# A change to a kernel

A Trainium2 kernel in Tile for eight cores. Each change is traced through the code before it is run; then its result is given, and at the end why.

## The inputs

From the reference program:

~~~python
kernel_name = 'mk_decoder_preln_d1_seqx_r4_df42ec'
~~~

The reference program's inputs, by name, type and shape, before any split over the cores:

~~~text
x: bfloat16 [32, 128, 256]
ctx_1024: bfloat16 [32, 128, 256]
L0_attn_Wq: bfloat16 [256, 256]
L0_attn_Wk: bfloat16 [256, 256]
L0_attn_Wv: bfloat16 [256, 256]
L0_attn_Wo: bfloat16 [256, 256]
L0_xattn_Wi_w: bfloat16 [8, 768]
L0_xattn_Wi_b: bfloat16 [8]
L0_xattn_Wf_w: bfloat16 [8, 768]
L0_xattn_Wf_b: bfloat16 [8]
L0_xattn_gn_w: bfloat16 [256]
L0_xattn_gn_b: bfloat16 [256]
L0_ffn_router_w: bfloat16 [256, 16]
L0_ffn_router_b: bfloat16 [16]
L0_ffn_w1: bfloat16 [16, 256, 512]
L0_ffn_b1: bfloat16 [16, 512]
L0_ffn_w2: bfloat16 [16, 512, 256]
L0_ffn_b2: bfloat16 [16, 256]
~~~

## The kernel

This version passes the check below. Lines that stand in the diff are not repeated here, as marked.

~~~python
# ... lines 1 to 3 stand in the diff
from concourse import mybir
BF = mybir.dt.bfloat16
F32 = mybir.dt.float32
ACT = mybir.ActivationFunctionType
OP = mybir.AluOpType
AX = mybir.AxisListType
NB = 4
D = 256
H = 8
HD = 32
E = 16
# ... lines 15 to 20 stand in the diff
def kernel(tc, ins, outs):
    nc = tc.nc
    x, ctx = ins["x"], ins["ctx_1024"]
    out = outs[0]
    with (
# ... lines 26 to 40 stand in the diff
        for i in range(2):
            nc.sync.dma_start(out=wrow[:, i], in_=ins[names[i]][:].rearrange("(g p) d -> p g d", p=128))
        nc.scalar.preload_act_table_set("natural_log_exp_and_others")
# ... lines 44 to 65 stand in the diff
        w2 = wp.tile([128, E, 4, D], BF, name="w2")
        for e in range(0, E, 2):
            nc.sync.dma_start(out=w1[:, e:e + 2], in_=ins["L0_ffn_w1"][e:e + 2].rearrange("e (k p) i -> p e k i", p=128))
            nc.sync.dma_start(out=w2[:, e:e + 2], in_=ins["L0_ffn_w2"][e:e + 2].rearrange("e (k p) i -> p e k i", p=128))
# ... lines 70 to 93 stand in the diff
        nc.gpsimd.tensor_tensor(out=sel1[:], in0=iden3[:, :, 0, :], in1=iden3[:, :, 1, :], op=OP.add)
        nc.gpsimd.tensor_tensor(out=sel1[:], in0=sel1[:], in1=iden3[:, :, 2, :], op=OP.add)
        seln = cp.tile([128, NB, 8], BF, name="seln")
        nc.gpsimd.tensor_scalar(seln[:], sel1[:], -1.0, None, op0=OP.mult)
        pmc = cp.tile([128, 4], F32, name="pmc")
        nc.vector.tensor_reduce(out=pmc[:], in_=iden3[:].rearrange("p b c h -> p c b h"), axis=AX.XY, op=OP.add)
        pm = cp.tile([128, 2], F32, name="pm")
        nc.vector.tensor_scalar(pm[:, 0:1], pmc[:, 0:1], -1.0, None, op0=OP.add)
# ... lines 102 to 108 stand in the diff
                for g in range(2):
# ... lines 110 to 122 stand in the diff
            pt = ptile([128, 2, 128], BF, "pt")
            for k in range(2):
                nc.tensor.transpose(pt[:, k], src[:, k * 128:(k + 1) * 128], ident[:])
# ... lines 126 to 147 stand in the diff
        def ctx_m():
            for q in range(4):
# ... lines 150 to 158 stand in the diff
                in0=ctx_sb[:].rearrange("p b (h d) -> p (b h) d", d=HD),
                in1=vms[:].unsqueeze(2).to_broadcast([128, NB * H, HD]), op=OP.subtract)
        def gate_w():
            for g in range(2):
# ... lines 163 to 176 stand in the diff
                stats(x_sb[:, b, :], mv1[:, b])
            rs = rstd(mv1[:, 2 * p:2 * p + 2, 1], 2, bias=epsT[:], tag="ln1")
            for b in (2 * p, 2 * p + 1):
                nc.vector.tensor_scalar(xn[:, b], x_sb[:, b, :], mv1[:, b, 0:1], rs[:, b % 2:b % 2 + 1], op0=OP.subtract, op1=OP.mult)
        wtrans(0, vcopy)
        wtrans(1, acopy)
        for b in BS:
            transpose2(xn[:, b], xnT[b][:], acopy)
        qks, P, rsum, vts, ots = {}, {}, {}, {}, {}
        for b in BS:
# ... lines 187 to 193 stand in the diff
            ctx_t(b)
        for b in BS:
            z = ptile([128, 2, 128], F32, "z")
# ... lines 197 to 218 stand in the diff
        ctx_v()
        ctx_m()
        for b in BS:
# ... lines 222 to 228 stand in the diff
            for g in range(2):
                nc.tensor.matmul(yy[:], lhsT=ots[b][:, g], rhs=WT[:, 3, g, :], start=(g == 0), stop=(g == 1))
            nc.vector.tensor_tensor(out=x1[:, b], in0=yy[:], in1=x_sb[:, b, :], op=OP.add)
            stats(x1[:, b], mv2[:, b])
        gi = pn.tile([128, 2, 256], F32, tag="n", name="gi")
        for g in range(2):
            for b in BS:
                for c6 in range(2, 6):
                    nc.tensor.matmul(gi[:, g, 0:128], lhsT=gpad[:, g, b, c6, :], rhs=ctxT[:, c6 % 2, b, :], start=(g == 0 and b == 0 and c6 == 2), stop=False)
        for p in range(2):
            rs = rstd(mv2[:, 2 * p:2 * p + 2, 1], 2, bias=epsT[:], tag="ln2")
            for bb in (2 * p, 2 * p + 1):
                nc.vector.tensor_scalar(qn[:, bb], x1[:, bb], mv2[:, bb, 0:1], rs[:, bb % 2:bb % 2 + 1], op0=OP.subtract, op1=OP.mult)
        for b in BS:
            nc.gpsimd.tensor_tensor(out=x1g[:, b], in0=x1[:, b], in1=gnb[:], op=OP.add)
            transpose2(qn[:, b], qnT[b][:], vcopy if b % 2 else acopy)
        for g in (1, 0):
            for b in BS:
                for c6 in range(2):
# ... lines 248 to 290 stand in the diff
            def ep_mm(b, hh):
                ep = ptile([128, 4, 128], F32, "ep")
                nc.tensor.matmul(ep[:], lhsT=ident[:], rhs=cmask[:].unsqueeze(1).to_broadcast([128, 4, 128]), start=True, stop=False)
# ... lines 294 to 307 stand in the diff
                if hh == 0:
                    numt = pn.tile([128, 2, 256], F32, tag="n", name="num")
                    num[b] = numt[:].rearrange("p a b -> p (a b)")[:, 0:H * (HD + 2)].rearrange("p (h d) -> p h d", h=H)
                ct = cts.pop((b, hh))
                for q in range(4):
                    nc.tensor.matmul(num[b][:, hh * 4 + q], lhsT=ct[:, q], rhs=vaug[:, b, hh * 4 + q, :], start=True, stop=True)
                if hh == 1:
                    acopy(numS[:, b], num.pop(b))
            for i in range(len(work) + 3):
                if i < len(work):
                    ep_mm(*work[i])
                if 1 <= i <= len(work):
                    st_mm(*work[i - 1])
                if i >= 3:
                    num_mm(*work[i - 3])
        def norm():
            st = {}
            for p in range(2):
# ... lines 326 to 351 stand in the diff
                nc.vector.tensor_tensor(out=x2[:, 2 * p + 1], in0=t2[:, 1], in1=x1g[:, 2 * p + 1], op=OP.add)
            for p in range(2):
                bs = slice(2 * p, 2 * p + 2)
                for b in (2 * p + 1, 2 * p):
                    stats(x2[:, b], mv3[:, b])
                st[p] = rstd(mv3[:, bs, 1], 2, bias=epsT[:], tag="ln3")
            for b in BS:
                nc.vector.tensor_scalar(hn[:, b], x2[:, b], mv3[:, b, 0:1], st[b // 2][:, b % 2:b % 2 + 1], op0=OP.subtract, op1=OP.mult)
                transpose2(hn[:, b], hnT[:, :, b, :], acopy)
        def router():
            rl = ptile([128, NB, E], F32, "rl")
# ... lines 363 to 422 stand in the diff
                (recv,) = cc.sems
                cc.remote_dma_broadcast_einops(every[h][:], mine, remote_sem=recv, repeat="R p f -> S p R f")
# ... lines 425 to 435 stand in the diff
~~~

## The check

Each version is built for the chip and then run in the instruction-level simulator with its race detector on. The run must end, and the outputs must be finite and agree with the reference within bounds. A version can fail by a data race, a semaphore race, a deadlock, NaN or inf, wrong values, a read of memory that it has not written, or a refusal by the build. The simulator fills memory that was never written with NaN and refuses most reads of bytes that still belong to an earlier tile. Tile gives a tile its slot at its first write; tiles of one tag take their slots in the order in which the code first writes them, while other ready work may be reordered; a deadlock over slots is found when the kernel is built. The race detector takes semaphore waits and drains, with what follows from them, as order. Queue order serves between TensorE's matmuls and transposes, except in the row-tile case below; on another engine it does not order a compute instruction's write after an earlier compute instruction's read, whatever the distance. It also counts as data races, when nothing orders them, two engines on one PSUM bank and 32-partition quadrant, reads included; two matmuls from different row tiles of one tiling mode into one bank and quadrant; and two Pool instructions in which different Q7 cores both read or both write the same 16 partitions, the cores being counted from each operand's start partition. A wait on an engine's compute instruction covers its earlier compute instructions. Most reads of SBUF or PSUM bytes last written under another tensor's name are refused, padding included.

## Change 1, to the kernel above

~~~diff
--- before.py
+++ after.py
@@ -1,3 +1,4 @@
+import contextlib
 import math
 import concourse.bass as bass
 import concourse.tile as tile
@@ -15,6 +16,10 @@
 INNER = 512
 TAU = HD ** 0.5
 NEG = -1.0e30
+CAP = 256
+NS = 1024
+NT = NS // 128
+YW = 2 * CAP + NS
 def input_shard_spec():
     ax = ("core_a", "core_b", "hbm")
     return {"x": (ax, None, None), "ctx_1024": (ax, None, None)}
@@ -26,15 +31,18 @@
         tc.sbuf_pool(name="const", bufs=1) as cp,
         tc.sbuf_pool(name="wts", bufs=1) as wp,
         tc.sbuf_pool(name="keep", bufs=1) as kp,
-        tc.sbuf_pool(name="work", bufs=2) as sp,
-        tc.psum_pool(name="pf", bufs=6) as pf,
+                tc.psum_pool(name="pf", bufs=5) as pf,
         tc.psum_pool(name="pn", bufs=2) as pn,
+        tc.psum_pool(name="pa", bufs=1) as pa,
     ):
+        front = contextlib.ExitStack()
+        fp = front.enter_context(tc.sbuf_pool(name="front", bufs=1))
+        fs = front.enter_context(tc.sbuf_pool(name="fwork", bufs=2))
         def ptile(shape, dt, name):
             return pf.tile(shape, dt, tag="f", name=name)
-        x_sb = kp.tile([128, NB, D], BF, name="x_sb")
-        ctx_sb = kp.tile([128, NB, D], BF, name="ctx_sb")
-        wrow = cp.tile([128, 4, 2, D], BF, name="wrow")
+        x_sb = fp.tile([128, NB, D], BF, name="x_sb")
+        ctx_sb = fp.tile([128, NB, D], BF, name="ctx_sb")
+        wrow = fp.tile([128, 4, 2, D], BF, name="wrow")
         nc.sync.dma_start(out=x_sb[:, 0:2, :], in_=x[0:2].rearrange("b s d -> s b d"))
         names = ["L0_attn_Wq", "L0_attn_Wk", "L0_attn_Wv", "L0_attn_Wo"]
         nc.scalar.dma_start(out=x_sb[:, 2:4, :], in_=x[2:4].rearrange("b s d -> s b d"))
@@ -44,22 +52,23 @@
         nc.scalar.dma_start(out=ctx_sb[:], in_=ctx[:].rearrange("b s d -> s b d"))
         for i in range(2, 4):
             nc.sync.dma_start(out=wrow[:, i], in_=ins[names[i]][:].rearrange("(g p) d -> p g d", p=128))
-        grow = cp.tile([8, 2, 768], BF, name="grow")
+        grow = fp.tile([8, 2, 768], BF, name="grow")
         nc.sync.dma_start(out=grow[:, 0, :], in_=ins["L0_xattn_Wi_w"][:, :])
         nc.sync.dma_start(out=grow[:, 1, :], in_=ins["L0_xattn_Wf_w"][:, :])
         brow8 = cp.tile([2, 8], BF, name="brow8")
         nc.sync.dma_start(out=brow8[0:1], in_=ins["L0_xattn_Wi_b"][:].rearrange("(o h) -> o h", o=1))
         nc.sync.dma_start(out=brow8[1:2], in_=ins["L0_xattn_Wf_b"][:].rearrange("(o h) -> o h", o=1))
-        gnw = cp.tile([128, D], BF, name="gnw")
-        gnb = cp.tile([128, D], BF, name="gnb")
+        gnw = fp.tile([128, D], BF, name="gnw")
+        gnb = fp.tile([128, D], BF, name="gnb")
         nc.sync.dma_start(out=gnb[:], in_=ins["L0_xattn_gn_b"][:].partition_broadcast(128))
         nc.sync.dma_start(out=gnw[:], in_=ins["L0_xattn_gn_w"][:].partition_broadcast(128))
         rb = cp.tile([128, E], BF, name="rb")
         nc.sync.dma_start(out=rb[:], in_=ins["L0_ffn_router_b"][:].partition_broadcast(128))
         rw = cp.tile([128, 2, E], BF, name="rw")
         nc.sync.dma_start(out=rw[:], in_=ins["L0_ffn_router_w"][:].rearrange("(k p) e -> p k e", p=128))
-        b1row = cp.tile([64, 128], BF, name="b1row")
-        nc.sync.dma_start(out=b1row[:], in_=ins["L0_ffn_b1"][:].rearrange("e (m p) -> (e m) p", p=128))
+        b1row = cp.tile([128, 128], BF, name="b1row")
+        nc.gpsimd.memset(b1row[64:128], 0.0)
+        nc.sync.dma_start(out=b1row[0:64], in_=ins["L0_ffn_b1"][:].rearrange("e (m p) -> (e m) p", p=128))
         b2sb = cp.tile([16, D], BF, name="b2sb")
         nc.sync.dma_start(out=b2sb[:], in_=ins["L0_ffn_b2"][:, :])
         w1 = wp.tile([128, E, 2, INNER], BF, name="w1")
@@ -70,24 +79,24 @@
         ident = cp.tile([128, 128], BF, name="ident")
         nc.gpsimd.memset(ident[:], 0.0)
         nc.gpsimd.affine_select(out=ident[:], in_=ident[:], compare_op=OP.not_equal, fill=1.0, base=0, pattern=[[-1, 128]], channel_multiplier=1)
-        bmask = cp.tile([128, 2, 8, 16], BF, name="bmask")
+        bmask = fp.tile([128, 2, 8, 16], BF, name="bmask")
         nc.gpsimd.memset(bmask[:], 0.0)
         nc.gpsimd.affine_select(out=bmask[:], in_=bmask[:], compare_op=OP.is_ge, fill=NEG, base=0, pattern=[[0, 2], [-16, 8], [0, 16]], channel_multiplier=1)
         nc.gpsimd.affine_select(out=bmask[:], in_=bmask[:], compare_op=OP.is_ge, fill=NEG, base=15, pattern=[[0, 2], [16, 8], [0, 16]], channel_multiplier=-1)
         epsT = cp.tile([128, 1], F32, name="epsT")
         nc.vector.memset(epsT[:], 1e-5)
-        ctxM = kp.tile([128, 2, 4, NB, 128], BF, name="ctxM")
-        gpad = cp.tile([128, 2, NB, 6, 128], BF, name="gpad")
+        ctxM = fp.tile([128, 2, 4, NB, 128], BF, name="ctxM")
+        gpad = fp.tile([128, 2, NB, 6, 128], BF, name="gpad")
         nc.gpsimd.memset(gpad[:], 0.0)
         nc.vector.memset(ctxM[:], 0.0)
-        ones = cp.tile([128, 128], F32, name="ones")
+        ones = fp.tile([128, 128], F32, name="ones")
         nc.vector.memset(ones[:], 1.0)
-        identf = cp.tile([128, 128], F32, name="identf")
+        identf = fp.tile([128, 128], F32, name="identf")
         nc.gpsimd.tensor_copy(identf[:], ident[:])
-        cmask = cp.tile([128, 128], BF, name="cmask")
+        cmask = fp.tile([128, 128], BF, name="cmask")
         nc.gpsimd.memset(cmask[:], 0.0)
         nc.gpsimd.affine_select(out=cmask[:], in_=cmask[:], compare_op=OP.is_ge, fill=NEG, base=0, pattern=[[1, 128]], channel_multiplier=-1)
-        iden3 = cp.tile([128, NB, 4, 8], BF, name="iden3")
+        iden3 = fp.tile([128, NB, 4, 8], BF, name="iden3")
         nc.gpsimd.memset(iden3[:], 0.0)
         nc.gpsimd.affine_select(out=iden3[:], in_=iden3[:], compare_op=OP.not_equal, fill=1.0, base=0, pattern=[[-32, NB], [-8, 4], [-1, 8]], channel_multiplier=1)
         sel1 = cp.tile([128, NB, 8], BF, name="sel1")
@@ -102,7 +111,32 @@
         nc.vector.tensor_scalar(pm[:, 1:2], pmc[:, 2:3], -1.0, None, op0=OP.mult)
         brow = cp.tile([2, NB * 4, 8], BF, name="brow")
         nc.gpsimd.tensor_copy(brow[:], brow8[:].unsqueeze(1).to_broadcast([2, NB * 4, 8]))
-        WT = cp.tile([128, 4, 2, D], BF, name="WT")
+        i1 = fp.tile([128, CAP], F32, name="i1")
+        nc.gpsimd.iota(i1[:], pattern=[[1, CAP]], base=1, channel_multiplier=0, allow_small_or_imprecise_dtypes=True)
+        iota1 = cp.tile([128, CAP], BF, name="iota1")
+        nc.gpsimd.tensor_copy(iota1[:], i1[:])
+        iotaS = cp.tile([32, NS], F32, name="iotaS")
+        nc.gpsimd.iota(iotaS[:], pattern=[[1, NS]], base=0, channel_multiplier=0, allow_small_or_imprecise_dtypes=True)
+        slot1 = cp.tile([128, NT], F32, name="slot1")
+        nc.gpsimd.iota(slot1[:], pattern=[[128, NT]], base=1, channel_multiplier=1, allow_small_or_imprecise_dtypes=True)
+        onesB = cp.tile([128, 128], BF, name="onesB")
+        nc.gpsimd.memset(onesB[:], 1.0)
+        triS = cp.tile([128, 128], BF, name="triS")
+        nc.gpsimd.memset(triS[:], 1.0)
+        nc.gpsimd.affine_select(out=triS[:], in_=triS[:], compare_op=OP.is_gt, fill=0.0, base=0, pattern=[[1, 128]], channel_multiplier=-1)
+        rmask = cp.tile([128, NB, E], F32, name="rmask")
+        nc.gpsimd.memset(rmask[:], 1.0)
+        nc.gpsimd.memset(rmask[:, :, 0:1], 0.0)
+        lgx = kp.tile([128, NB, E + 4], F32, name="lgx")
+        nc.gpsimd.memset(lgx[:, :, E:E + 4], -3.0e38)
+        mkx = kp.tile([128, NB, E + 1], BF, name="mkx")
+        wx = kp.tile([128, NB, E + 1], BF, name="wx")
+        gx = kp.tile([128, NB, E + 1], BF, name="gx")
+        for t in (mkx, wx, gx):
+            nc.gpsimd.memset(t[:, :, 0:1], 0.0)
+        tg = kp.tile([128, NB, 3, 32], BF, name="tg")
+        nc.gpsimd.memset(tg[:], 0.0)
+        WT = fp.tile([128, 4, 2, D], BF, name="WT")
         def wtrans(i, eng):
             pt = ptile([128, 2, 2, 128], BF, "pt")
             for kd in range(2):
@@ -110,13 +144,13 @@
                     nc.tensor.transpose(pt[:, kd, g], wrow[:, i, g, kd * 128:(kd + 1) * 128], ident[:])
             eng(WT[:, i].rearrange("p k d -> p (k d)"), pt[:].rearrange("p k g o -> p (k g o)"))
         def rstd(var, n, bias=None, scale=1.0, tag="ln"):
-            ln = sp.tile([128, n], F32, tag=tag + "l", name="ln", bufs=4)
+            ln = fs.tile([128, n], F32, tag=tag + "l", name="ln", bufs=4)
             nc.scalar.activation(ln[:], var, ACT.Ln, bias=(bias if bias is not None else 0.0), scale=scale)
-            rs = sp.tile([128, n], F32, tag=tag + "r", name="rs", bufs=4)
+            rs = fs.tile([128, n], F32, tag=tag + "r", name="rs", bufs=4)
             nc.scalar.activation(rs[:], ln[:], ACT.Exp, scale=-0.5)
             return rs
         def stats(src, mv):
-            st = sp.tile([128, 6], F32, tag="st", name="st", bufs=4)
+            st = fs.tile([128, 6], F32, tag="st", name="st", bufs=4)
             nc.vector.bn_stats(out=st[:], in_=src)
             nc.vector.bn_aggr(out=mv, in_=st[:])
         def transpose2(src, dst, eng):
@@ -126,22 +160,19 @@
             eng(dst, pt[:])
         vcopy = nc.vector.tensor_copy
         acopy = nc.scalar.copy
-        hnT = kp.tile([128, 2, NB, 128], BF, name="hnT")
-        acc = kp.tile([128, NB, D], F32, name="acc")
-        gate = kp.tile([128, NB, E], F32, name="gate")
+        hnT = fp.tile([128, 2, NB, 128], BF, name="hnT")
         obf = kp.tile([128, NB, D], BF, name="obf")
-        x1 = kp.tile([128, NB, D], F32, name="x1")
-        x1g = kp.tile([128, NB, D], F32, name="x1g")
-        xn = kp.tile([128, NB, D], BF, name="xn")
-        qn = kp.tile([128, NB, D], BF, name="qn")
-        xnT = [kp.tile([128, 2, 128], BF, name=f"xnT{b}") for b in range(NB)]
-        qnT = [kp.tile([128, 2, 128], BF, name=f"qnT{b}") for b in range(NB)]
+        x1 = fp.tile([128, NB, D], F32, name="x1")
+        x1g = fp.tile([128, NB, D], F32, name="x1g")
+        xn = fp.tile([128, NB, D], BF, name="xn")
+        qn = fp.tile([128, NB, D], BF, name="qn")
+        xnT = [fp.tile([128, 2, 128], BF, name=f"xnT{b}") for b in range(NB)]
+        qnT = [fp.tile([128, 2, 128], BF, name=f"qnT{b}") for b in range(NB)]
         mv1 = kp.tile([128, NB, 2], F32, name="mv1")
         mv2 = kp.tile([128, NB, 2], F32, name="mv2")
         BS = range(NB)
-        vaug = kp.tile([128, NB, H, HD + 2], BF, name="vaug")
-        ctxT = kp.tile([128, 2, NB, 128], BF, name="ctxT")
-        b1T = cp.tile([128, 64], F32, name="b1T")
+        vaug = fp.tile([128, NB, H, HD + 2], BF, name="vaug")
+        ctxT = fp.tile([128, 2, NB, 128], BF, name="ctxT")
         gbias = cp.tile([128, 2], F32, name="gbias")
         def ctx_t(b):
             transpose2(ctx_sb[:, b], ctxT[:, :, b, :], vcopy if b % 2 else acopy)
@@ -150,9 +181,9 @@
                 (nc.vector if q < 2 else nc.gpsimd).tensor_copy(ctxM[32 * q:32 * q + 32, :, q], ctxT[32 * q:32 * q + 32])
         def ctx_v():
             nc.gpsimd.memset(vaug[:, :, :, HD:HD + 2], 1.0)
-            vm = sp.tile([128, NB * H], F32, name="vm")
+            vm = fs.tile([128, NB * H], F32, name="vm")
             nc.vector.tensor_reduce(out=vm[:], in_=ctx_sb[:].rearrange("p b (h d) -> p (b h) d", d=HD), axis=AX.X, op=OP.add)
-            vms = sp.tile([128, NB * H], F32, name="vms")
+            vms = fs.tile([128, NB * H], F32, name="vms")
             nc.vector.tensor_scalar(vms[:], vm[:], 1.0 / HD, None, op0=OP.mult)
             nc.gpsimd.tensor_tensor(
                 out=vaug[:, :, :, 0:HD].rearrange("p b h d -> p (b h) d"),
@@ -163,14 +194,12 @@
                 pt = ptile([128, 6, 8], BF, "pt")
                 for c6 in range(6):
                     nc.tensor.transpose(pt[:, c6], grow[:, g, c6 * 128:(c6 + 1) * 128], ident[0:8, 0:8])
-                gts8 = sp.tile([128, 6, 8], BF, tag="gts8", name="gts8")
+                gts8 = fs.tile([128, 6, 8], BF, tag="gts8", name="gts8")
                 acopy(gts8[:], pt[:])
                 for b in BS:
                     (vcopy if b % 2 else acopy)(gpad[:, g, b, :, 32 * b:32 * b + 32].rearrange("p c (r h) -> p c r h", h=8), gts8[:].unsqueeze(2).to_broadcast([128, 6, 4, 8]))
             pt = ptile([128, 128], BF, "pt")
-            nc.tensor.transpose(pt[:, 0:64], b1row[:], ident[0:64, 0:64])
             nc.tensor.transpose(pt[:, 64:66], brow[:].rearrange("o a h -> o (a h)"), ident[0:2, 0:2])
-            acopy(b1T[:], pt[:, 0:64])
             acopy(gbias[:], pt[:, 64:66])
         for p in range(2):
             for b in (2 * p, 2 * p + 1):
@@ -187,7 +216,7 @@
             qk = ptile([128, 2, D], F32, "qk")
             for k in range(2):
                 nc.tensor.matmul(qk[:], lhsT=xnT[b][:, k], rhs=WT[:, 0:2, k, :], start=(k == 0), stop=(k == 1))
-            qks[b] = sp.tile([128, 2, D], BF, tag="qks", name="qks", bufs=4)
+            qks[b] = fs.tile([128, 2, D], BF, tag="qks", name="qks", bufs=4)
             (acopy if b % 2 == 0 else vcopy)(qks[b][:], qk[:])
         wtrans(2, vcopy)
         for b in BS:
@@ -197,22 +226,22 @@
             nc.tensor.matmul(z[:], lhsT=ident[:], rhs=bmask[:].rearrange("p g a c -> p g (a c)"), start=True, stop=False)
             for g in range(2):
                 nc.tensor.matmul(z[:, g], lhsT=qks[b][:, 1, g * 128:(g + 1) * 128], rhs=qks[b][:, 0, g * 128:(g + 1) * 128], start=False, stop=(g == 1))
-            nm = sp.tile([128, 2], F32, tag="nm", name="nm", bufs=4)
+            nm = fs.tile([128, 2], F32, tag="nm", name="nm", bufs=4)
             nc.vector.tensor_reduce(out=nm[:], in_=z[:], axis=AX.X, op=OP.max)
-            nms = sp.tile([128, 2], F32, tag="nms", name="nms", bufs=4)
+            nms = fs.tile([128, 2], F32, tag="nms", name="nms", bufs=4)
             nc.vector.tensor_scalar(nms[:], nm[:], -0.25, None, op0=OP.mult)
-            P[b] = sp.tile([128, 2, 128], BF, tag="P", name="P", bufs=4)
-            ssum = sp.tile([128, 2], F32, tag="ssum", name="ssum", bufs=4)
+            P[b] = fs.tile([128, 2, 128], BF, tag="P", name="P", bufs=4)
+            ssum = fs.tile([128, 2], F32, tag="ssum", name="ssum", bufs=4)
             for g in range(2):
                 nc.scalar.activation(P[b][:, g], z[:, g], ACT.Exp, bias=nms[:, g:g + 1], scale=0.25, accum_out=ssum[:, g:g + 1])
-            rsum[b] = sp.tile([128, 2], F32, tag="rsum", name="rsum", bufs=4)
+            rsum[b] = fs.tile([128, 2], F32, tag="rsum", name="rsum", bufs=4)
             nc.vector.reciprocal(rsum[b][:], ssum[:])
         for b in BS:
             vt = ptile([128, 2, 128], F32, "vt")
             for g in range(2):
                 for k in range(2):
                     nc.tensor.matmul(vt[:, g], lhsT=WT[:, 2, k, g * 128:(g + 1) * 128], rhs=xnT[b][:, k], start=(k == 0), stop=(k == 1))
-            vts[b] = sp.tile([128, 2, 128], BF, tag="vts", name="vts", bufs=4)
+            vts[b] = fs.tile([128, 2, 128], BF, tag="vts", name="vts", bufs=4)
             nc.vector.tensor_tensor(out=vts[b][:], in0=vt[:], in1=rsum[b][:].unsqueeze(2).to_broadcast([128, 2, 128]), op=OP.mult)
         wtrans(3, acopy)
         gate_w()
@@ -222,7 +251,7 @@
             ot = ptile([128, 2, 128], F32, "ot")
             for g in range(2):
                 nc.tensor.matmul(ot[:, g], lhsT=P[b][:, g], rhs=vts[b][:, g], start=True, stop=True)
-            ots[b] = sp.tile([128, 2, 128], BF, tag="ots", name="ots", bufs=4)
+            ots[b] = fs.tile([128, 2, 128], BF, tag="ots", name="ots", bufs=4)
             acopy(ots[b][:], ot[:])
         for b in BS:
             yy = ptile([128, D], F32, "yy")
@@ -248,43 +277,43 @@
                     nc.tensor.matmul(gi[:, g, 0:128], lhsT=gpad[:, g, b, c6, :], rhs=qnT[b][:, c6], start=False, stop=(g == 0 and b == NB - 1 and c6 == 1))
         gif, gii = gi[:, 1, 0:128], gi[:, 0, 0:128]
         R = 128
-        fa = sp.tile([R, 128], F32, tag="fa", name="fa", bufs=1)
+        fa = fs.tile([R, 128], F32, tag="fa", name="fa", bufs=1)
         nc.scalar.activation(fa[:], gif, ACT.Abs, bias=gbias[:, 1:2])
         nc.scalar.activation(fa[:], fa[:], ACT.Exp, scale=-1.0)
         nc.scalar.activation(fa[:], fa[:], ACT.Ln, bias=1.0)
-        fm = sp.tile([R, 128], F32, tag="fm", name="fm", bufs=1)
+        fm = fs.tile([R, 128], F32, tag="fm", name="fm", bufs=1)
         nc.vector.tensor_scalar(fm[:], gif, gbias[:, 1:2], 0.0, op0=OP.add, op1=OP.min)
-        ls = sp.tile([R, 128], F32, tag="ls", name="ls", bufs=1)
+        ls = fs.tile([R, 128], F32, tag="ls", name="ls", bufs=1)
         nc.vector.tensor_tensor(out=ls[:], in0=fm[:], in1=fa[:], op=OP.subtract)
-        cs = sp.tile([R, 128], F32, tag="cs", name="cs", bufs=1)
+        cs = fs.tile([R, 128], F32, tag="cs", name="cs", bufs=1)
         nc.vector.tensor_tensor_scan(out=cs[:], data0=ones[:], data1=ls[:], initial=0.0, op0=OP.mult, op1=OP.add)
-        ng = sp.tile([R, 128], F32, tag="ng", name="ng", bufs=1)
+        ng = fs.tile([R, 128], F32, tag="ng", name="ng", bufs=1)
         nc.vector.scalar_tensor_tensor(out=ng[:], in0=cs[:], scalar=gbias[:, 0:1], in1=gii, op0=OP.subtract, op1=OP.subtract)
-        nmx = sp.tile([R, 128], F32, tag="nmx", name="nmx", bufs=1)
+        nmx = fs.tile([R, 128], F32, tag="nmx", name="nmx", bufs=1)
         nc.vector.tensor_tensor_scan(out=nmx[:], data0=ones[:], data1=ng[:], initial=3.0e38, op0=OP.mult, op1=OP.min)
         def split(src, nme, eng):
-            hi = sp.tile([R, 128], BF, tag=nme + "hi", name="hi", bufs=1)
+            hi = fs.tile([R, 128], BF, tag=nme + "hi", name="hi", bufs=1)
             eng.tensor_copy(hi[:], src[:])
-            t = sp.tile([R, 128], F32, tag=nme + "t", name="t", bufs=1)
+            t = fs.tile([R, 128], F32, tag=nme + "t", name="t", bufs=1)
             nc.vector.scalar_tensor_tensor(out=t[:], in0=hi[:], scalar=pm[:, 0:1], in1=src[:], op0=OP.mult, op1=OP.add)
-            u = sp.tile([R, 128], BF, tag=nme + "u", name="u", bufs=1)
+            u = fs.tile([R, 128], BF, tag=nme + "u", name="u", bufs=1)
             eng.tensor_copy(u[:], t[:])
-            s = sp.tile([R, 128], BF, tag=nme + "s", name="s", bufs=1)
+            s = fs.tile([R, 128], BF, tag=nme + "s", name="s", bufs=1)
             nc.vector.scalar_tensor_tensor(out=s[:], in0=u[:], scalar=pm[:, 1:2], in1=t[:], op0=OP.mult, op1=OP.add)
             return s
         gs = split(ng, "g", nc.gpsimd)
         ms = split(nmx, "m", nc.vector)
-        dd = sp.tile([R, 128], F32, tag="dd", name="dd", bufs=1)
+        dd = fs.tile([R, 128], F32, tag="dd", name="dd", bufs=1)
         nc.gpsimd.tensor_tensor(out=dd[:], in0=nmx[:], in1=cs[:], op=OP.subtract)
         dtp = ptile([128, R], F32, "dtp")
         nc.tensor.transpose(dtp[:], dd[:], identf[:])
-        emT = sp.tile([128, NB, 8], F32, tag="em", name="em", bufs=1)
+        emT = fs.tile([128, NB, 8], F32, tag="em", name="em", bufs=1)
         nc.scalar.activation(emT[:], dtp[:].rearrange("p (b c h) -> p b c h", b=NB, c=4)[:, :, 0, :], ACT.Exp)
         nc.gpsimd.tensor_scalar(emT[:], emT[:], TAU, None, op0=OP.mult)
         x2 = kp.tile([128, NB, D], F32, name="x2")
         hn = kp.tile([128, NB, D], BF, name="hn")
         mv3 = kp.tile([128, NB, 2], F32, name="mv3")
-        numS = kp.tile([128, NB, H, HD + 2], F32, name="numS")
+        numS = fp.tile([128, NB, H, HD + 2], F32, name="numS")
         def xa_ep():
             work = [(b, hh) for b in BS for hh in range(2)]
             eps, sts, cts, num = {}, {}, {}, {}
@@ -294,14 +323,14 @@
                 nc.tensor.matmul(ep[:], lhsT=gs[:], rhs=seln[:, b, hh * 4:hh * 4 + 4].unsqueeze(2).to_broadcast([128, 4, 128]), start=False, stop=False)
                 for q in range(4):
                     nc.tensor.matmul(ep[:, q], lhsT=sel1[:, b, hh * 4 + q:hh * 4 + q + 1].to_broadcast([128, 128]), rhs=ms[:], start=False, stop=(q == 3))
-                dm = sp.tile([128, 4, 128], BF, tag="dm", name="dm", bufs=4)
+                dm = fs.tile([128, 4, 128], BF, tag="dm", name="dm", bufs=4)
                 nc.scalar.activation(dm[:], ep[:], ACT.Exp)
                 eps[(b, hh)] = dm
             def st_mm(b, hh):
                 st = ptile([128, 4, 128], F32, "stp")
                 for q in range(4):
                     nc.tensor.matmul(st[:, q], lhsT=ctxM[:, hh, q, b, :], rhs=qnT[b][:, hh], start=True, stop=True)
-                ct = sp.tile([128, 4, 128], BF, tag="ct", name="ct", bufs=4)
+                ct = fs.tile([128, 4, 128], BF, tag="ct", name="ct", bufs=4)
                 nc.vector.tensor_tensor(out=ct[:], in0=st[:], in1=eps.pop((b, hh))[:], op=OP.mult)
                 cts[(b, hh)] = ct
             def num_mm(b, hh):
@@ -326,26 +355,26 @@
                 bs = slice(2 * p, 2 * p + 2)
                 num = numS[:, bs, :, 0:HD]
                 dn = numS[:, bs, :, HD]
-                sq = sp.tile([128, 2, H, HD], F32, tag="sq", name="sq")
+                sq = fs.tile([128, 2, H, HD], F32, tag="sq", name="sq")
                 nc.scalar.activation(sq[:], num, ACT.Square)
-                den = sp.tile([128, 2, H], F32, tag="den", name="den")
+                den = fs.tile([128, 2, H], F32, tag="den", name="den")
                 nc.vector.scalar_tensor_tensor(out=den[:], in0=dn, scalar=-1.0, in1=emT[:, bs], op0=OP.mult, op1=OP.max)
                 nc.vector.tensor_tensor(out=den[:], in0=dn, in1=den[:], op=OP.max)
                 nc.vector.tensor_scalar(den[:], den[:], TAU * 1e-6, (HD * 1e-5) ** 0.5, op0=OP.add, op1=OP.mult)
-                n2 = sp.tile([128, 2, H], F32, tag="n2", name="n2")
+                n2 = fs.tile([128, 2, H], F32, tag="n2", name="n2")
                 nc.vector.tensor_tensor(out=n2[:], in0=den[:], in1=den[:], op=OP.mult)
-                var = sp.tile([128, 2, H], F32, tag="var", name="var")
+                var = fs.tile([128, 2, H], F32, tag="var", name="var")
                 nc.vector.tensor_reduce(out=var[:], in_=sq[:], axis=AX.X, op=OP.add)
-                v2 = sp.tile([128, 2 * H], F32, tag="v2", name="v2")
+                v2 = fs.tile([128, 2 * H], F32, tag="v2", name="v2")
                 nc.vector.tensor_tensor(out=v2[:], in0=var[:].rearrange("p a h -> p (a h)"), in1=n2[:].rearrange("p a h -> p (a h)"), op=OP.add)
                 st[p] = rstd(v2[:], 2 * H, scale=1.0 / HD, tag="gn")
             t2s = {}
             for p in range(2):
                 bs = slice(2 * p, 2 * p + 2)
                 num = numS[:, bs, :, 0:HD]
-                t1 = sp.tile([128, 2, D], BF, tag="t1", name="t1")
+                t1 = fs.tile([128, 2, D], BF, tag="t1", name="t1")
                 nc.vector.tensor_tensor(out=t1[:].rearrange("p a (h d) -> p a h d", h=H), in0=num, in1=st[p][:].rearrange("p (a h) -> p a h", a=2).unsqueeze(3).to_broadcast([128, 2, H, HD]), op=OP.mult)
-                t2 = sp.tile([128, 2, D], BF, tag="t2", name="t2")
+                t2 = fs.tile([128, 2, D], BF, tag="t2", name="t2")
                 nc.vector.tensor_tensor(out=t2[:], in0=t1[:], in1=gnw[:].unsqueeze(1).to_broadcast([128, 2, D]), op=OP.mult)
                 t2s[p] = t2
                 nc.gpsimd.tensor_tensor(out=x2[:, 2 * p], in0=t2[:, 0], in1=x1g[:, 2 * p], op=OP.add)
@@ -363,60 +392,182 @@
             for b in BS:
                 for k in range(2):
                     nc.tensor.matmul(rl[:, b], lhsT=hnT[:, k, b, :], rhs=rw[:, k], start=(k == 0), stop=(k == 1))
-            lg = sp.tile([128, NB, E], F32, tag="lg", name="lg")
-            nc.vector.tensor_tensor(out=lg[:], in0=rl[:], in1=rb[:].unsqueeze(1).to_broadcast([128, NB, E]), op=OP.add)
-            t8 = sp.tile([128, NB, 8], F32, tag="t8", name="t8")
+            lg = lgx[:, :, 0:E]
+            nc.vector.tensor_tensor(out=lg, in0=rl[:], in1=rb[:].unsqueeze(1).to_broadcast([128, NB, E]), op=OP.add)
+            t8 = fs.tile([128, NB, 8], F32, tag="t8", name="t8")
             for b in BS:
-                nc.vector.max(out=t8[:, b], in_=lg[:, b])
-            ee = sp.tile([128, NB, E], F32, tag="ee", name="ee")
-            nc.vector.tensor_tensor(out=ee[:], in0=lg[:], in1=t8[:, :, 0:1].to_broadcast([128, NB, E]), op=OP.subtract)
+                nc.vector.max(out=t8[:, b], in_=lgx[:, b, 0:E])
+            ee = fs.tile([128, NB, E], F32, tag="ee", name="ee")
+            nc.vector.tensor_tensor(out=ee[:], in0=lg, in1=t8[:, :, 0:1].to_broadcast([128, NB, E]), op=OP.subtract)
             nc.scalar.activation(ee[:], ee[:], ACT.Exp)
-            mk = sp.tile([128, NB, E], F32, tag="mk", name="mk")
-            nc.vector.tensor_tensor(out=mk[:], in0=lg[:], in1=t8[:, :, 3:4].to_broadcast([128, NB, E]), op=OP.is_ge)
-            cc = sp.tile([128, NB, E], F32, tag="cc", name="cc")
-            nc.vector.tensor_tensor(out=cc[:], in0=mk[:], in1=ee[:], op=OP.mult)
-            cs4 = sp.tile([128, NB], F32, tag="cs4", name="cs4")
+            nc.vector.memset(t8[:, :, 4:8], -3.0e38)
+            lr = fs.tile([128, NB, E + 4], F32, tag="lr", name="lr")
+            for b in BS:
+                nc.vector.match_replace(out=lr[:, b], in_to_replace=t8[:, b], in_values=lgx[:, b], imm_value=3.0e38)
+            mk = mkx[:, :, 1:E + 1]
+            nc.vector.tensor_tensor(out=mk, in0=lg, in1=lr[:, :, 0:E], op=OP.not_equal)
+            rk = ptile([128, NB, E], F32, "rk")
+            for h in range(2):
+                a, b = 2 * h, 2 * h + 1
+                nc.tensor.matmul(rk[:, a], lhsT=triS[:], rhs=mkx[:, a, 1:E + 1], start=(h == 0), stop=False)
+                nc.tensor.matmul(rk[:, b], lhsT=triS[:], rhs=mkx[:, b, 1:E + 1], start=False, stop=False)
+                nc.tensor.matmul(rk[:, b], lhsT=onesB[:], rhs=mkx[:, a, 1:E + 1], start=False, stop=(h == 1))
+            nc.vector.scalar_tensor_tensor(out=wx[:, :, 1:E + 1], in0=rk[:], scalar=1.0, in1=mk, op0=OP.add, op1=OP.mult)
+            cinc = fs.tile([128, NB, E], F32, tag="cinc", name="cinc")
+            nc.vector.tensor_tensor_scan(out=cinc[:].rearrange("p b e -> p (b e)"), data0=rmask[:].rearrange("p b e -> p (b e)"), data1=mkf(mk), initial=0.0, op0=OP.mult, op1=OP.add)
+            cex = fs.tile([128, NB, 2, E], BF, tag="cex", name="cex")
+            nc.vector.tensor_tensor(out=cex[:], in0=cinc[:].unsqueeze(2).to_broadcast([128, NB, 2, E]), in1=mk.unsqueeze(2).to_broadcast([128, NB, 2, E]), op=OP.subtract)
+            rp = ptile([128, 2, 2, E], F32, "rp")
+            for h in range(2):
+                for t in range(2):
+                    b = 2 * h + t
+                    nc.tensor.matmul(rp[0:1, h, 0], lhsT=onesB[:, 0:1], rhs=mkx[:, b, 1:E + 1], start=(h == 0 and t == 0), stop=False)
+                    nc.tensor.matmul(rp[0:1, h, 1], lhsT=onesB[:, 0:1], rhs=cex[:, b, 0], start=False, stop=(h == 1 and t == 1))
+            nc.vector.tensor_scalar(cnt[:, 0], rp[0:1, :, 0], 1.0, None, op0=OP.max)
+            nc.vector.tensor_scalar(cnt[:, 1], rp[0:1, :, 1], float(CAP), None, op0=OP.add)
+            op_ = ptile([32, 4], F32, "op")
+            for h in range(2):
+                for t in range(2):
+                    b = 2 * h + t
+                    nc.tensor.matmul(op_[:, h:h + 1], lhsT=cex[:, b].rearrange("p r e -> p (r e)"), rhs=onesB[:, 0:1], start=(h == 0 and t == 0), stop=False)
+                    nc.tensor.matmul(op_[0:16, 2 + h:3 + h], lhsT=mkx[:, b, 0:E], rhs=onesB[:, 0:1], start=False, stop=(h == 1 and t == 1))
+            nc.vector.tensor_copy(offc[:], op_[:, 0:2])
+            nc.vector.tensor_copy(cnc[:], op_[0:16, 2:4])
+            nc.vector.tensor_tensor(out=tg[:, :, 0, 0:E], in0=wx[:, :, 1:E + 1], in1=wx[:, :, 0:E], op=OP.subtract)
+            cc = fs.tile([128, NB, E], F32, tag="cc", name="cc")
+            nc.vector.tensor_tensor(out=cc[:], in0=mk, in1=ee[:], op=OP.mult)
+            cs4 = fs.tile([128, NB], F32, tag="cs4", name="cs4")
             nc.vector.tensor_reduce(out=cs4[:], in_=cc[:], axis=AX.X, op=OP.add)
-            rc = sp.tile([128, NB], F32, tag="rc", name="rc")
+            rc = fs.tile([128, NB], F32, tag="rc", name="rc")
             nc.vector.reciprocal(rc[:], cs4[:])
-            nc.vector.tensor_tensor(out=gate[:], in0=cc[:], in1=rc[:].unsqueeze(2).to_broadcast([128, NB, E]), op=OP.mult)
-            gtp = ptile([16, NB, 128], F32, "gtp")
-            for b in BS:
-                nc.tensor.transpose(gtp[:, b], gate[:, b, :], identf[:])
-            gts = sp.tile([16, NB, 128], BF, tag="gts", name="gts")
-            vcopy(gts[:], gtp[:])
-            for p in range(2):
-                bb = ptile([128, 2, D], F32, "bb")
-                for t in range(2):
-                    nc.tensor.matmul(bb[:, t], lhsT=gts[:, 2 * p + t], rhs=b2sb[:], start=True, stop=True)
-                nc.vector.tensor_tensor(out=acc[:, 2 * p:2 * p + 2], in0=bb[:], in1=x2[:, 2 * p:2 * p + 2], op=OP.add)
+            nc.vector.tensor_tensor(out=gx[:, :, 1:E + 1], in0=cc[:], in1=rc[:].unsqueeze(2).to_broadcast([128, NB, E]), op=OP.mult)
+            gd = fs.tile([128, NB, E], F32, tag="gd", name="gd")
+            nc.gpsimd.tensor_tensor(out=gd[:], in0=gx[:, :, 1:E + 1], in1=gx[:, :, 0:E], op=OP.subtract)
+            nc.gpsimd.tensor_copy(tg[:, :, 1, 0:E], gd[:])
+            nc.gpsimd.tensor_tensor(out=tg[:, :, 1, E:2 * E], in0=gd[:], in1=tg[:, :, 1, 0:E], op=OP.subtract)
+            nc.gpsimd.tensor_copy(tg[:, :, 2, 0:E], gx[:, :, 1:E + 1])
+        def mkf(mk):
+            m = fs.tile([128, NB, E], F32, tag="mkf", name="mkf")
+            nc.gpsimd.tensor_copy(m[:], mk)
+            return m[:].rearrange("p b e -> p (b e)")
+        cnt = kp.tile([1, 2, 2, E], mybir.dt.int32, name="cnt")
+        offc = kp.tile([32, 2], F32, name="offc")
+        cnc = kp.tile([16, 2], BF, name="cnc")
         xa_ep()
         norm()
         router()
-        hms = {}
-        def up(half, e):
-            b0 = 2 * half
-            hm = sp.tile([128, 4, 256], BF, tag="hm", name="hm", bufs=3)
+        front.close()
+        back = contextlib.ExitStack()
+        mp = back.enter_context(tc.sbuf_pool(name="moe", bufs=1))
+        sp = back.enter_context(tc.sbuf_pool(name="mwork", bufs=2))
+        PE_, ACT_ = mybir.EngineType.PE, mybir.EngineType.Activation
+        Lm = {}
+        LT = [mp.tile([128, NT, CAP], BF, name=f"LT{h}") for h in range(2)]
+        S1 = [mp.tile([32, NS], BF, name=f"S1{h}") for h in range(2)]
+        wgt = [mp.tile([32, 3, CAP], BF, name=f"wgt{h}") for h in range(2)]
+        locs = [mp.tile([128, NT], F32, name=f"locs{h}") for h in range(2)]
+        ysT = [mp.tile([128, 2, YW], BF, name=f"ysT{h}") for h in range(2)]
+        every = [mp.tile([128, 8, 2 * D], BF, name=f"every{h}") for h in range(2)]
+        accp = {}
+        def build_L(h, g):
+            Lm[(h, g)] = sp.tile([128, 2, 4, CAP], BF, tag="Lm", name="Lm", bufs=6)
+            for t in range(2):
+                nc.vector.tensor_tensor(
+                    out=Lm[(h, g)][:, t], in0=iota1[:].unsqueeze(1).to_broadcast([128, 4, CAP]),
+                    in1=wx[:, 2 * h + t, 1 + 4 * g:5 + 4 * g].unsqueeze(2).to_broadcast([128, 4, CAP]), op=OP.is_equal)
+        def prep_T(h):
+            tp = ptile([32, 3, 2, 128], BF, "tp")
+            for t in range(2):
+                for k in range(3):
+                    nc.tensor.transpose(tp[:, k, t], tg[:, 2 * h + t, k], ident[:])
+            vcopy(wgt[h][:].rearrange("p k c -> p (k c)"), tp[:].rearrange("p k t c -> p (k t c)"))
+            nc.vector.tensor_scalar(S1[h][:], iotaS[:], offc[:, h:h + 1], None, op0=OP.is_ge)
+            lp = ptile([128, NT], F32, "lp")
+            for s in range(NT):
+                nc.tensor.matmul(lp[:, s:s + 1], lhsT=S1[h][0:16, s * 128:(s + 1) * 128], rhs=cnc[:, h:h + 1], start=(s == 0), stop=(s == NT - 1))
+            nc.vector.scalar_tensor_tensor(out=locs[h][:], in0=lp[:], scalar=-1.0, in1=slot1[:], op0=OP.mult, op1=OP.add)
+            accp[h] = pa.tile([128, 2, D], F32, tag="a", name="accp")
+            for t in range(2):
+                nc.tensor.matmul(accp[h][:, t], lhsT=wgt[h][0:16, 2, t * 128:(t + 1) * 128], rhs=b2sb[:], start=(t == 0), stop=False)
+        def build_LT(h, s2):
+            V = ptile([128, 2, CAP], F32, "V")
+            G = ptile([128, 2, CAP], F32, "G")
+            for i in range(2):
+                s = 2 * s2 + i
+                nc.tensor.matmul(V[:, i], lhsT=S1[h][0:16, s * 128:(s + 1) * 128], rhs=wgt[h][0:16, 0], start=(i == 0), stop=(i == 1))
+            for i in range(2):
+                s = 2 * s2 + i
+                nc.tensor.matmul(G[:, i], lhsT=S1[h][:, s * 128:(s + 1) * 128], rhs=wgt[h][:, 1], start=(i == 0), stop=(i == 1))
+            Gs = sp.tile([128, 2, CAP], BF, tag="Gs", name="Gs")
+            vcopy(Gs[:], G[:])
+            for i in range(2):
+                s = 2 * s2 + i
+                nc.vector.scalar_tensor_tensor(out=LT[h][:, s], in0=V[:, i], scalar=locs[h][:, s:s + 1], in1=Gs[:, i], op0=OP.is_equal, op1=OP.mult)
+        one = {e: nc.engines[e].to_reg(1) for e in (PE_, ACT_)}
+        c2, ccap, cyw = (nc.scalar.to_reg(v) for v in (2, CAP, YW))
+        regs = {}
+        def load_regs(h):
+            _, n_pe = nc.values_load_multi_w_load_instructions(cnt[0:1, 0, h, :], engines=[PE_], min_val=1, max_val=CAP, skip_runtime_bounds_check_because="counts of a half's 256 tokens, clamped to at least 1")
+            _, n_act = nc.values_load_multi_w_load_instructions(cnt[0:1, 0, h, :], engines=[ACT_], min_val=1, max_val=CAP, skip_runtime_bounds_check_because="counts of a half's 256 tokens, clamped to at least 1")
+            _, o_act = nc.values_load_multi_w_load_instructions(cnt[0:1, 1, h, :], engines=[ACT_], min_val=CAP, max_val=CAP + NS, skip_runtime_bounds_check_because="prefix sums of the counts")
+            regs[h] = (n_pe, n_act, o_act)
+        psh = [nc.tensor.shape_register(i) for i in range(8)]
+        ash = [nc.scalar.shape_register(i) for i in range(12)]
+        st_hm = {}
+        def stage_a(h, e):
+            n_pe, n_act, o_act = regs[h]
+            o = one[PE_]
+            q = 2 * (e % 4)
+            nc.tensor.move_shape([psh[q], psh[q + 1]], [[(o, n_pe[e]), (o, o), (o, o), (o, o)], [(0, n_pe[e]), (o, o), (o, o), (o, o)]])
+            sm, sb = psh[q], psh[q + 1]
+            xg = ptile([128, 2, CAP], F32, "xg")
+            first = True
+            for dc in range(2):
+                for t in range(2):
+                    b = 2 * h + t
+                    nc.tensor.matmul(xg[:, dc].shape_from_register(sm), lhsT=hn[:, b, dc * 128:(dc + 1) * 128], rhs=Lm[(h, e // 4)][:, t, e % 4].shape_from_register(sm), start=(t == 0), stop=(t == 1))
+            o = one[ACT_]
+            q = 3 * (e % 4)
+            A, Bi, Bo = ash[q:q + 3]
+            nc.scalar.move_shape([A, Bi, Bo], [
+                [(o, n_act[e]), (ccap, c2), (o, o), (o, o)],
+                [(o, n_act[e]), (0, c2), (ccap, c2), (o, o)],
+                [(o, n_act[e]), (o_act[e], c2), (cyw, c2), (o, o)]])
+            xgs = sp.tile([128, 2, CAP], BF, tag="xgs", name="xgs", bufs=3)
+            fl = lambda t: t[:].rearrange("p a c -> p (a c)")
+            nc.scalar.activation(fl(xgs).shape_from_register(A), fl(xg).shape_from_register(A), ACT.Copy)
+            return dict(h=h, e=e, xgs=xgs, A=A, Bi=Bi, Bo=Bo, sm=sm, sb=sb)
+        def stage_b(w):
+            h, e, sm = w["h"], w["e"], w["sm"]
+            hm = sp.tile([128, 4, CAP], BF, tag="hm", name="hm", bufs=3)
             for m2 in range(2):
-                hp = ptile([128, 2, 256], F32, "hp")
+                hp = pn.tile([128, 2, CAP], F32, tag="n", name="hp")
                 for mi in range(2):
                     m = 2 * m2 + mi
+                    em_ = 4 * e + m
+                    nc.tensor.matmul(hp[:, mi].shape_from_register(sm), lhsT=b1row[:], rhs=ident[:, em_:em_ + 1].to_broadcast([128, CAP]).shape_from_register(w["sb"]), start=True, stop=False)
                     for k in range(2):
-                        nc.tensor.matmul(hp[:, mi], lhsT=w1[:, e, k, m * 128:(m + 1) * 128], rhs=hnT[:, k, b0:b0 + 2, :], start=(k == 0), stop=(k == 1))
-                    nc.scalar.activation(hm[:, m], hp[:, mi], ACT.Gelu, bias=b1T[:, e * 4 + m:e * 4 + m + 1])
-            hms[(half, e)] = hm
-        def down(half, e):
-            b0 = 2 * half
-            hm = hms.pop((half, e))
-            yp = pn.tile([128, 2, 256], F32, tag="n", name="yp")
+                        nc.tensor.matmul(hp[:, mi].shape_from_register(sm), lhsT=w1[:, e, k, m * 128:(m + 1) * 128], rhs=w["xgs"][:, k].shape_from_register(sm), start=False, stop=(k == 1))
+                nc.scalar.activation(hm[:, 2 * m2:2 * m2 + 2].rearrange("p a c -> p (a c)").shape_from_register(w["A"]), hp[:].rearrange("p a c -> p (a c)").shape_from_register(w["A"]), ACT.Gelu)
+            w["hm"] = hm
+        def stage_c(w):
+            h, e, sm, hm = w["h"], w["e"], w["sm"], w["hm"]
+            yT = ptile([128, 2, CAP], F32, "yT")
+            for dc in range(2):
+                for m in range(4):
+                    nc.tensor.matmul(yT[:, dc].shape_from_register(sm), lhsT=w2[:, e, m, dc * 128:(dc + 1) * 128], rhs=hm[:, m].shape_from_register(sm), start=(m == 0), stop=(m == 3))
+            nc.scalar.activation(ysT[h][:].rearrange("p a c -> p (a c)").shape_from_register(w["Bo"]), yT[:].rearrange("p a c -> p (a c)").unsqueeze(1).to_broadcast([128, YW // CAP, 2 * CAP]).shape_from_register(w["Bi"]), ACT.Copy)
+        def comb(h, s):
+            tr = ptile([128, 2, 128], BF, "tr")
+            for dc in range(2):
+                nc.tensor.transpose(tr[:, dc], ysT[h][:, dc, CAP + s * 128:CAP + (s + 1) * 128], ident[:])
+            yg = sp.tile([128, D], BF, tag="yg", name="yg", bufs=3)
+            vcopy(yg[:], tr[:].rearrange("p a c -> p (a c)"))
             for t in range(2):
-                for m in range(4):
-                    nc.tensor.matmul(yp[:, t], lhsT=hm[:, m, t * 128:(t + 1) * 128], rhs=w2[:, e, m, :], start=(m == 0), stop=(m == 3))
-            for t in range(2):
-                b = b0 + t
-                dst = obf[:, b, :] if e == E - 1 else acc[:, b, :]
-                nc.vector.scalar_tensor_tensor(out=dst, in0=yp[:, t], scalar=gate[:, b, e:e + 1], in1=acc[:, b, :], op0=OP.mult, op1=OP.add)
-        every = [kp.tile([128, 8, 2 * D], BF, name=f"every{h}") for h in range(2)]
+                nc.tensor.matmul(accp[h][:, t], lhsT=LT[h][:, s, t * 128:(t + 1) * 128], rhs=yg[:], start=False, stop=(s == NT - 1 and t == 1))
+        def fin(h):
+            nc.vector.tensor_tensor(out=obf[:, 2 * h:2 * h + 2], in0=accp[h][:], in1=x2[:, 2 * h:2 * h + 2], op=OP.add)
+            send(h)
         def send(h):
             mine = obf[:, 2 * h:2 * h + 2].rearrange("p b d -> p (b d)")
             with tc.collective(replica_groups=[list(range(8))], shared_outs=[every[h][:]], sems=1) as cc:
@@ -425,11 +576,29 @@
                 cc.wait_inc(recv, 16, acquire=[every[h][:]])
             for t in range(2):
                 nc.sync.dma_start(out=out[:].rearrange("(r b) s d -> s r b d", r=8)[:, :, 2 * h + t], in_=every[h][:, :, t * D:(t + 1) * D])
-        seq = [(h, e) for h in range(2) for e in range(E)]
-        up(*seq[0])
-        for i, (h, e) in enumerate(seq):
-            if i + 1 < len(seq):
-                up(*seq[i + 1])
-            down(h, e)
-            if e == E - 1:
-                send(h)
+        for h in range(2):
+            for g in range(4):
+                build_L(h, g)
+            prep_T(h)
+            load_regs(h)
+        with tc.manual_schedule(engines={PE_, ACT_}):
+            jobs = []
+            seq = [(h, e) for h in range(2) for e in range(E)]
+            ws = {}
+            for i in range(len(seq) + 2):
+                if i < len(seq):
+                    ws[i] = stage_a(*seq[i])
+                if 0 <= i - 1 < len(seq):
+                    stage_b(ws[i - 1])
+                if 0 <= i - 2 < len(seq):
+                    stage_c(ws.pop(i - 2))
+                    h, e = seq[i - 2]
+                    if e < 4:
+                        build_LT(h, e)
+                    if h == 1 and e < NT:
+                        comb(0, e)
+            for s in range(NT):
+                comb(1, s)
+        fin(0)
+        fin(1)
+        back.close()
~~~

### Trace

1. Hunks in order.
 - Constants: CAP 256, NS 1024, NT 8, YW 1536.
 - Pools: pf goes from 6 to 5 banks, pn stays at 2, `pa` is new with bufs=1. `front`/`fwork` replace many const/keep tiles.
 - b1row becomes [128,128] with a memset tail.
 - New constants and keep tiles: i1, iota1, iotaS, slot1, onesB, triS, rmask, lgx, mkx, wx, gx, tg. b1T is removed.
 - sp is renamed to fs in the front half.
 - The router gains rank, count and offset matmuls, plus cnt, offc and cnc.
 - `front.close()`, then the back pools, then a sparse MoE with shape registers.
 - The tail has prep for both halves, a manual schedule for PE and ACT, then fin(0) and fin(1).

2. PSUM total: 5 + 2 + 1 = 8 banks. The largest tiles are [128,2,256] F32 = 2048 bytes, one bank each. Full, but it fits.

3. SBUF: w1 is 16·2·512·2 = 32 KiB and w2 is 32 KiB. The back holds LT 8, S1 4, wgt 3, ysT 12, every 16, Lm 6·4 = 24, xgs 3, hm 6, Gs 2, yg 1.5 KiB, about 80 KiB. Const and keep add about 17 KiB. With the back pools open, that is well below the roughly 208 KiB the Trainium skill's SBUF page gives as usable; `front` and `fwork`, closed before, are not counted here.

4. b1row: rows 64–127 are memset and rows 0–63 come from DMA, so the K=128 matmul against a column of ident reads only written bytes. Column `4*e+m` ≤ 63 selects the bias row. The bias is right without b1T, and its transpose is gone with its only reader.

5. Top-4 mask: `max` gives t8, then t8[4:8] becomes -3e38. lgx pads four columns of -3e38 for those to match, so only the four largest logits are replaced by 3e38. `not_equal` then marks exactly four experts per token, and a half has 256·4 = 1024 = NS assignments.

6. Ranks: does the start flag in rk wipe a sum? Only rk[:,0] has start=True, and it is first in the bank. Later columns find clear bits and overwrite, then add. The PSUM page describes this idiom. wx holds rank+1 ≤ 256, exact in bf16.

7. Counts and offsets: cinc resets at each block through rmask column 0, so cex is an exclusive prefix ≤ 4, exact in bf16. op_ sums it into offsets. `op_[0:16, 2+h]` uses different columns from `op_[:, h]`, and only one matmul starts the bank. cnc holds the previous expert's count, ≤ 256, exact in bf16. lp at slot s sums these to the offset of the owning expert, so locs is the 1-based local rank. V telescopes wx differences to that expert's ranks. The values agree.

8. Gates: gd = hi + lo, in tg columns 0–15 and 16–31 of plane 1. S1 repeats its rows for both. Plane 2 feeds the b2 matmul over 16 rows. tg was zeroed whole, so the transposed [32,...] planes contain no unwritten bytes.

9. An expert with zero tokens: cnt is clamped to 1, and xg is zero because no Lm entry equals the rank. Its output lands in the slot that the next non-empty expert rewrites later in ACT order. If the last experts are empty, the write falls at 256+1024 = 1280 < 1536, in bounds. Bo writes once at offset 0 (the dump area) and once at o_act, for both dc planes at step 1536. Slots 256..1279 all get written before comb(0,0) at trip i-2 = 16.

10. Operand rules: build_LT reads V from PSUM and Gs from SBUF, one PSUM tensor. Pool instructions added take SBUF only. hp, xg and yT finish one column group before the next start in that bank, so nothing pending is cleared.

11. Lm: bufs=6, but eight tiles are written by build_L before the loop. Lm(1,2) needs Lm(0,0) free, after stage_a(0,3). The writes are on VectorE, which is outside `engines={PE_, ACT_}`, so other ready vector work can move past. prep_T(1) reads no Lm. This need not lock.

12. accp: `pa` has bufs=1 and both halves use tag "a". prep_T(0) writes accp[0]; prep_T(1) writes accp[1] with `nc.tensor.matmul(accp[h][:, t], ...)`. Both calls stand before the manual schedule. Who releases accp[0]? Its last accessor is `fin(0)`, reading `accp[h][:]` on VectorE after the block. fin(0) needs comb(0,7), a TensorE matmul at trip i-2 = 23 in the block.

13. Does that close a ring? accp[1]'s first write needs the slot, so fin(0), so comb(0,7), on the queue whose order is given by hand. Written order on TensorE is: prep_T(1)'s b2 matmuls, stage_a(0,0), ..., comb(0,7), ..., comb(1,0). If the hand-ordered block starts only after the earlier TensorE instructions, the b2 matmul of half 1 waits for comb(0,7), which sits behind it: a cycle. If the scheduler may slip the pre-block matmul into the block, the place between comb(0,7) and comb(1,0) works, since fin(0) on VectorE is free to move up. Nothing printed here says how such a block treats earlier instructions. The hand order makes the first reading more plausible.

14. Other places: load_regs, called for both halves, loads 32 values on PE and 64 on ACT. The register limit is not stated, so this remains a lesser build risk. The pf ring in the loop (xg, yT, V, G, tr over 5 slots) has readers that follow in the same or the next trip, so it turns over.

15. Weighing: arithmetic, bounds and accumulation flags close. The slot of accp is the strongest fault: one bank for two accumulators, the second's first write placed before the first's last uses, with TensorE order fixed by hand. The forecast is a slot deadlock found at the build, with a pass if the scheduler may defer the b2 matmuls into the block.

Verdict before the run: it deadlocks (chance of passing: 35 in 100).

### Result

The version passed the check.

## Why change 1 passed

A near version read memory that it had not written, or went out of bounds:

~~~text
concourse.bass_interp.WorkerFailure: Worker process crashed during simulation: 1 (exit code 1), 2 (exit code 1), 3 (exit code 1), 4 (exit code 1), 5 (exit code 1), 6 (exit code 1), 7 (exit code 1), 8 (exit code 1)
Worker 1 raised RuntimeError: Attempt to read data for sbuf tensor hm_1321 (id: 216) accessed memory that's potentially conflicting with
- vts_419 (line 244, id: 98)
(The other workers' errors are in this exception's `raised`, and on stderr.)
~~~

From that version to this one:

~~~diff
--- before.py
+++ after.py
@@ -512,11 +512,11 @@
             _, o_act = nc.values_load_multi_w_load_instructions(cnt[0:1, 1, h, :], engines=[ACT_], min_val=CAP, max_val=CAP + NS, skip_runtime_bounds_check_because="prefix sums of the counts")
             regs[h] = (n_pe, n_act, o_act)
-        psh = [nc.tensor.shape_register(i) for i in range(4)]
-        ash = [nc.scalar.shape_register(i) for i in range(6)]
+        psh = [nc.tensor.shape_register(i) for i in range(8)]
+        ash = [nc.scalar.shape_register(i) for i in range(12)]
         st_hm = {}
         def stage_a(h, e):
             n_pe, n_act, o_act = regs[h]
             o = one[PE_]
-            q = 2 * (e % 2)
+            q = 2 * (e % 4)
             nc.tensor.move_shape([psh[q], psh[q + 1]], [[(o, n_pe[e]), (o, o), (o, o), (o, o)], [(0, n_pe[e]), (o, o), (o, o), (o, o)]])
             sm, sb = psh[q], psh[q + 1]
@@ -528,5 +528,5 @@
                     nc.tensor.matmul(xg[:, dc].shape_from_register(sm), lhsT=hn[:, b, dc * 128:(dc + 1) * 128], rhs=Lm[(h, e // 4)][:, t, e % 4].shape_from_register(sm), start=(t == 0), stop=(t == 1))
             o = one[ACT_]
-            q = 3 * (e % 2)
+            q = 3 * (e % 4)
             A, Bi, Bo = ash[q:q + 3]
             nc.scalar.move_shape([A, Bi, Bo], [
~~~

The near version broke on the lifetime of the shape registers. In trip i the code issues `stage_a` for job i, then `stage_b` for i-1, then `stage_c` for i-2, so three jobs still need their registers. `stage_a` rewrites its set with `move_shape`, while `stage_c` later uses the handles kept in `w`: `sm` on TensorE, `Bi` and `Bo` on ScalarE. The rule, read from the code, is that no set may be rewritten before its job's `stage_c`.

Here `q = 2 * (e % 4)` and `q = 3 * (e % 4)` give four sets (8 and 12 registers). Jobs i, i-1 and i-2 never share one. The half boundary holds too, since e=15 takes set 3 and the next e=0 takes set 0.

The near version had `e % 2`. At trip 2, `stage_a(0, 2)` rewrote set 0 before `stage_c` of expert 0. Expert 0's `hm` had been written for expert 0's count, and was then read with expert 2's. The same happens for every later pair. Wherever the later count is larger, the matmul reads columns of `hm` never written there. The message fits this: a read of `hm_1321` touches bytes still belonging to `vts_419`, a tile of the closed `fwork` pool. Which expert pair tripped it is not printed.

On a chip. No chip run of this version is shown, and a pass in the simulator leaves that open.

The trace in hindsight. Step 13 went wrong, and step 15 and the verdict carried its error on. Step 12 is right that `accp[h] = pa.tile([128, 2, D], F32, tag="a", name="accp")` has one slot, which is free only after `fin(0)`; step 13 then held it more plausible that half 1's b2 matmuls are fixed on TensorE ahead of the manual block. Step 13 itself found the legal place, between `comb(0,7)` and `comb(1,0)`, and then ranked the lock higher without a printed line or rule for it. The same lines stand in the passing version, so they form no deadlock; where the builder put those matmuls is not shown.

No step visited the registers' reuse. Step 14 only counted the loaded values. Setting `q = 2 * (e % 4)` beside the trip's three stages would have shown three live sets out of four, and that two sets would fail.

Steps 2 to 12 recount correctly: 79.5 KiB in step 3, and `i - 2` = 16 and 23, which is trips 18 and 25, for `comb(0,0)` in step 9 and `comb(0,7)` in step 12.

To carry over. In a software pipeline that passes reused shape registers between stages, count the jobs whose last use is still ahead when the first stage rewrites a set, the job it is rewritten for included, and require at least that many sets, the wrap at the loop's boundary included.
